# A change to a kernel

A Trainium2 kernel in raw Bass. Each change is traced through the code before it is run; then its result is given, and at the end why.

## The inputs

The reference program's inputs, by name, type and shape:

~~~text
x: float32 [3125, 128]
src: int32 [103125]
dst: int32 [103125]
edge_attr_64: float32 [103125, 64]
L0_gnn_W1: float32 [128, 128]
L0_gnn_b1: float32 [128]
L0_gnn_W2: float32 [128, 128]
L0_gnn_b2: float32 [128]
L1_gnn_W: float32 [128, 128]
L1_gnn_att: float32 [4, 32]
L2_gnn_gamma: float32 [128]
L2_gnn_beta: float32 [128]
L2_gnn_Wl: float32 [128, 256]
L2_gnn_bl: float32 [256]
L2_gnn_Wr: float32 [128, 256]
L2_gnn_br: float32 [256]
L2_gnn_att: float32 [2, 128]
L2_gnn_res_W: float32 [128, 128]
L2_gnn_bias: float32 [128]
L3_gnn_k2f_W: float32 [64, 128]
L3_gnn_Wi: float32 [128, 128]
L3_gnn_bi: float32 [128]
L3_gnn_Wj: float32 [128, 128]
L3_gnn_bj: float32 [128]
L3_gnn_res_int_W1: float32 [3, 128, 128]
L3_gnn_res_int_b1: float32 [3, 128]
L3_gnn_res_int_W2: float32 [3, 128, 128]
L3_gnn_res_int_b2: float32 [3, 128]
L3_gnn_dense_W: float32 [128, 128]
L3_gnn_dense_b: float32 [128]
L3_gnn_u: float32 [128]
L3_gnn_res_at_W1: float32 [2, 128, 128]
L3_gnn_res_at_b1: float32 [2, 128]
L3_gnn_res_at_W2: float32 [2, 128, 128]
L3_gnn_res_at_b2: float32 [2, 128]
~~~

## The kernel

This version passes the check below. Parts that the changes do not touch are left out, as marked.

~~~python
import math
from contextlib import ExitStack
import numpy as np
import concourse.bass as bass
from concourse import mybir
ALU = mybir.AluOpType
ACT = mybir.ActivationFunctionType
AX = mybir.AxisListType
F32 = mybir.dt.float32
I32 = mybir.dt.int32
BF16 = mybir.dt.bfloat16
FP16 = mybir.dt.float16
P = 128
F = 128
WIN = 20
PARTS = 3
# ... lines 17 to 20 left out
SENT = SUB - 1
RING = 4
DEEP = 6
# ... lines 24 to 27 left out
NEAR = 2.0 ** 97
CHUNK = 512
BANKS = 8
GROUP = 24
# ... lines 32 to 39 left out
def ceil_div(a, b):
    return -(-a // b)
# ... lines 42 to 45 left out
def over_tiles(eng, tiles, stages, head=1, ring=RING):
# ... lines 47 to 61 left out
def wait_count(eng, sem, count):
    if not isinstance(count, int) or count > 0:
        eng.wait_ge(sem, count)
# ... lines 65 to 69 left out
        self.tiles = ins["src_flat"].shape[0]
# ... lines 71 to 75 left out
        self.heads, self.stride, self.cells = heads, stride, heads * stride
# ... lines 77 to 87 left out
    def sem(self, name):
        s = self.ctx.enter_context(self.nc.semaphore(f"{self.name}_{name}"))
        self.sems.append(s)
        return s
# ... lines 92 to 118 left out
def load_everything(k):
    nc, ins = k.nc, k.ins
    B, T, N = k.blocks, k.tiles, k.n_nodes
    k.bank = [k.ctx.enter_context(nc.psum_tensor(f"bank{i}", [P, CHUNK], F32)) for i in range(BANKS)]
# ... lines 123 to 126 left out
    k.acc = k.sb("acc", [P, 2, N])
# ... lines 128 to 149 left out
    k.small = k.sb("small", [P, 16])
# ... lines 151 to 154 left out
    k.rows = k.wide[:, :, :].rearrange("p a n -> p (a n)")[:, 0:T * WIN]
# ... lines 156 to 214 left out
    k.sums = [nc.dram_tensor(f"sums{j}", [N + P, F], F32).ap() for j in range(SENT)]
# ... lines 216 to 220 left out
    matrices, rows, columns = (k.sb(name, [P, ins[name].shape[1]]) for name in ("matrices", "rows", "columns"))
# ... lines 222 to 225 left out
        for name, width in names:
# ... lines 227 to 342 left out
def place_windows(k):
    nc, T = k.nc, k.tiles
    with Stage(k, "windows") as st:
        placed, local = st.sem("placed"), st.sem("local")
        with st.block() as block:
            @block.vector
            def _(dve):
                dve.tensor_scalar(k.base[:, :], k.first[:, :], k.win_off[:, 0:1], None, ALU.add).then_inc(placed, 1)
                dve.wait_ge(placed, 1)
                dve.tensor_tensor(k.local[:, :].rearrange("p (t j) -> p t j", j=SUB),
                                  k.dst_f[:, :].rearrange("p (t j) -> p t j", j=SUB),
                                  k.base[:, :].unsqueeze(2).to_broadcast([P, T, SUB]),
                                  ALU.subtract).then_inc(local, 1)
# ... lines 356 to 367 left out
class Locals:
    def __init__(self, st):
        self.placed, self.local, self.limited = st.sem("placed"), st.sem("local"), st.sem("limited")
        self.turned, self.copied, self.stored = st.sem("local_turned"), st.sem("local_copied"), st.sem("local_stored")
def place(k, dve, lo):
    dve.tensor_scalar(k.base[:, :], k.first[:, :], k.win_off[:, 0:1], None, ALU.add).then_inc(lo.placed, 1)
    dve.wait_ge(lo.placed, 1)
    dve.tensor_tensor(k.local[:, :].rearrange("p (t j) -> p t j", j=SUB),
                      k.dst_f[:, :].rearrange("p (t j) -> p t j", j=SUB),
                      k.base[:, :].unsqueeze(2).to_broadcast([P, k.tiles, SUB]), ALU.subtract).then_inc(lo.local, 1)
# ... lines 378 to 388 left out
def store_locals(k, sp, lo):
    flat = k.local_rows.rearrange("t (j e) -> (t j) e", e=P)
    for b, at, n in local_blocks(k):
        sp.wait_ge(lo.copied, b + 1)
        sp.dma_start(flat[at:at + n, :], local_copies(k)[0:n, at:at + P]).then_inc(lo.stored, 16)
    sp.wait_ge(lo.stored, 16 * len(local_blocks(k)))
def choose_passes(k, n_edges):
# ... lines 396 to 398 left out
    with Stage(k, "choice") as st:
        counted, summed, step = st.sem("counted"), st.sem("summed"), st.sem("step")
        with st.block() as block:
            @block.vector
            def _(dve):
                dve.tensor_reduce(k.small[:, 0:1], k.member[:, :], AX.X, ALU.add).then_inc(counted, 1)
# ... lines 405 to 410 left out
                dve.tensor_scalar(k.rebuild_i[:, :], k.small[:, 1:2], float(1 - k.tiles), float(k.tiles),
                                  ALU.mult, ALU.add)
                dve.tensor_scalar(k.win_step[:, :], k.small[:, 1:2], float(-WIN), float(WIN), ALU.mult, ALU.add)
                dve.tensor_scalar(k.first[:, :], k.first[:, :], k.small[:, 1:2], None, ALU.mult)
            @block.tensor
            def _(pe):
                pe.wait_ge(counted, 1)
                pe.matmul(k.bank[0][:, 0:1], k.ones[:, :], k.small[:, 0:1], start=True,
# ... lines 419 to 431 left out
class Rows:
    def __init__(self, weight, bias, table, parts):
        self.weight, self.bias, self.table, self.parts = weight, bias, table, parts
        self.width = weight.shape[1]
def project(k, name, src, jobs, clears=(), residual=None, late=(), fetch=()):
    J, cs = len(jobs), chunks(k.n_nodes)
    width = jobs[0].width
    per = CHUNK // width
    units = [(lo, min(lo + per, k.blocks)) for lo in range(0, k.blocks, per)]
    U, S = len(units), RING
    split = J - 1
# ... lines 443 to 446 left out
    def columns(u):
        return (units[u][1] - units[u][0]) * width
    def rows(u, i):
        n = columns(u)
        kept = held[:, u * CHUNK:u * CHUNK + n] if jobs[i].table is not None else flat(u % S)[:, 0:n]
        return kept.rearrange("p (b f) -> p b f", f=width)
    def rest(u):
        return flat(u % S)[:, CHUNK:CHUNK + columns(u)].rearrange("p (b f) -> p b f", f=width)
    def piece(u):
        size = PARTS * CHUNK
        return pieces[:, (u % S) * size:(u % S) * size + PARTS * columns(u)].rearrange("p (b c f) -> p b c f",
                                                                                      c=PARTS, f=width)
    def bank(n):
        return k.bank[n % BANKS]
    with Stage(k, name) as st:
        ready, taken, cut1, cut2 = st.sem("ready"), st.sem("taken"), st.sem("cut1"), st.sem("cut2")
# ... lines 463 to 468 stand in the diff
            def _(pe):
                for u, (lo, hi) in enumerate(units):
                    for i, job in enumerate(jobs):
                        n = u * J + i
                        wait_count(pe, taken, n + 1 - BANKS)
                        for b in range(lo, hi):
                            mm = pe.matmul(bank(n)[:, (b - lo) * width:(b - lo + 1) * width],
                                           src[:, b * P:(b + 1) * P], job.weight, start=True, stop=True)
                        mm.then_inc(ready, 1)
                if residual is not None:
                    pe.wait_ge(taken, U * J)
                    for c, (lo, hi) in enumerate(cs):
                        pe.matmul(k.bank[c][:, 0:hi - lo], residual[0], src[:, lo:hi], start=True,
# ... lines 482 to 508 stand in the diff
                    if n < U:
                        act.wait_ge(taken, n * J + split + 1)
                        wait_count(act, stored[n % S], 16 * (n // S))
                        act.copy(piece(n)[:, :, 0, :], rows(n, split)).then_inc(rounded[0], 1)
                    if 0 <= n - 1 < U:
                        act.wait_ge(cut1, n)
                        act.copy(piece(n - 1)[:, :, 1, :], rest(n - 1)).then_inc(rounded[1], 1)
                    if n - 2 >= 0:
                        act.wait_ge(cut2, n - 1)
                        act.copy(piece(n - 2)[:, :, 2, :], rest(n - 2)).then_inc(rounded[2], 1)
                if residual is not None:
                    for c, (lo, hi) in enumerate(cs):
                        act.wait_ge(residual_ready, c + 1)
                        act.activation(residual[2][:, lo:hi], k.bank[c][:, 0:hi - lo], ACT.Identity,
# ... lines 523 to 539 stand in the diff
                    lo, hi = units[u]
                    for i, job in enumerate(jobs):
                        if job.table is not None:
                            sp.wait_ge(taken, u * J + i + 1)
                            sp.dma_start(job.table[lo * P:hi * P, :].rearrange("(b p) f -> p b f", p=P),
                                         rows(u, i)).then_inc(kept, 16)
                def store_pieces(u):
                    lo, hi = units[u]
                    sp.wait_ge(rounded[2], u + 1)
                    sp.dma_start(jobs[split].parts[lo * P:hi * P, :, :].rearrange("(b p) c f -> p b c f", p=P),
                                 piece(u)).then_inc(stored[u % S], 16)
                for to, held_in in fetch:
                    sp.dma_start(to, held_in).then_inc(fetched, 16)
                for n in range(U + 3):
                    if n < U:
# ... lines 555 to 557 left out
                wait_count(sp, kept, 16 * U * sum(job.table is not None for job in jobs))
                wait_count(sp, fetched, 16 * len(fetch))
                for i in range(S):
                    sp.wait_ge(stored[i], 16 * ceil_div(U - i, S))
def split_rows(k, name, rows, rest, parts, late=(), clears=()):
    width = rows.shape[1] // k.blocks
    groups = [(b, min(b + 5, k.blocks)) for b in range(0, k.blocks, 5)]
    G = len(groups)
    def cut(a, g):
        return a[:, groups[g][0] * width:groups[g][1] * width]
    with Stage(k, name) as st:
        rounded, left = ([st.sem(f"rounded{c}") for c in range(PARTS)],
                         [st.sem(f"left{c}") for c in range(PARTS - 1)])
        with st.block() as block:
            @block.scalar
            def _(act):
                for g in range(G):
                    act.copy(cut(parts[0], g), cut(rows, g)).then_inc(rounded[0], 1)
                for c in range(1, PARTS):
                    for g in range(G):
                        act.wait_ge(left[c - 1], g + 1)
                        act.copy(cut(parts[c], g), cut(rest, g)).then_inc(rounded[c], 1)
            @block.vector
            def _(dve):
                for c in range(PARTS - 1):
                    for g in range(G):
                        dve.wait_ge(rounded[c], g + 1)
                        if c > 0:
                            dve.wait_ge(left[c - 1], g + 1)
                        dve.tensor_tensor(cut(rest, g), cut(rows if c == 0 else rest, g), cut(parts[c], g),
                                          ALU.subtract).then_inc(left[c], 1)
            @block.sync
            def _(sp):
                for table, zeros, zeroed in clears:
                    sp.dma_start(table, zeros).then_inc(zeroed, 16)
                for landed, count in late:
                    sp.wait_ge(landed, count)
        st.sems.extend(landed for landed, count in late)
def normalise(k, name, src, dst, relu=False, weigh=None, turned=None, func=None, scale=1.0, bias=0.0, total=None):
    B, cs = k.blocks, chunks(k.n_nodes)
# ... lines 598 to 607 left out
    with Stage(k, name) as st:
# ... lines 609 to 612 left out
        turned_ready, taken, totalled = st.sem("turned_ready"), st.sem("taken"), st.sem("totalled")
        with st.block() as block:
            @block.vector
            def _(dve):
# ... lines 617 to 626 left out
                dve.tensor_tensor(apart, half_stats[:, :, 1], half_stats[:, :, 4], ALU.subtract).then_inc(step, 1)
# ... lines 628 to 658 left out
            def _(act):
                act.preload_act_table_set("sqrt_and_others")
                act.wait_ge(varied, 1)
                act.activation(root, var, ACT.Sqrt, bias=k.eps[:, 0:1], scale=1.0 / F).then_inc(rooted, 1)
                act.wait_ge(offset_ready, 1)
                for g in by_scalar:
                    at = span(g)
                    for b in range(at.start, at.stop):
                        a = act.activation(dst[:, b, :], src[:, b, :], ACT.Relu if relu else ACT.Identity,
                                           bias=offset[:, b:b + 1], scale=inverse[:, b:b + 1])
                    a.then_inc(act_normed, 1)
                if turned is not None:
                    for g, (lo, hi) in enumerate(cs):
                        act.wait_ge(turned_ready, g + 1)
                        if func is None:
                            act.copy(turned[:, lo:hi], k.bank[g][:, 0:hi - lo]).then_inc(taken, 1)
# ... lines 675 to 713 left out
def gather_sems(st, ring=RING):
# ... lines 715 to 718 left out
def repeated(k, one_pass, rows=False):
# ... lines 720 to 725 left out
def count_degrees(k):
# ... lines 727 to 747 left out
    def one_pass():
        with Stage(k, "deg") as st:
            placed, local_ready, same_ready = st.sem("placed"), st.sem("local_ready"), st.sem("same_ready")
            turned, taken, numbered, step = st.sem("turned"), st.sem("taken"), st.sem("numbered"), st.sem("step")
            group_tallied, copied = st.sem("group_tallied"), st.sem("copied")
            low_ready, high_ready, added = st.sem("low_ready"), st.sem("high_ready"), st.sem("added")
            with st.block() as block:
# ... lines 755 to 835 left out
                def _(act):
                    act.wait_ge(turned, 1)
                    for i, (at, n) in enumerate(halves):
                        last = act.copy(base_of[0:n, i:i + 1], based[0:n, i:i + 1])
# ... lines 840 to 875 left out
def over_groups(eng, tiles, lags, body):
    full, rest = tiles // GROUP, tiles % GROUP
# ... lines 878 to 972 left out
def build_counts(k, parts):
    def one_pass():
        count_cells(k)
        with Stage(k, "build") as st:
            hot_ready, counted, evicted = st.sem("hot_ready"), st.sem("counted"), st.sem("evicted")
            summed, kept, adds_begun, added = st.sem("summed"), st.sem("kept"), st.sem("adds_begun"), st.sem("added")
            stored = [st.sem(f"stored{i}") for i in range(2)]
# ... lines 980 to 1066 left out
        hot_ready, counted, evicted, stored, free = (st.sem("hot_ready"), st.sem("counted"), st.sem("evicted"),
                                                     st.sem("stored"), st.sem("free"))
# ... lines 1069 to 1093 left out
def sum_counted(k, parts):
    def one_pass():
        count_cells(k)
        rebuild_counts(k)
        with Stage(k, "counted") as st:
            loaded = [st.sem(f"loaded{i}") for i in range(2)]
            summed, kept, adds_begun, added = st.sem("summed"), st.sem("kept"), st.sem("adds_begun"), st.sem("added")
            with st.block() as block:
# ... lines 1102 to 1112 left out
                def _(pe):
                    def sums(now):
# ... lines 1115 to 1138 left out
def load_pair(k, sp, table, ends, pairs, windows, dst_loaded, win_loaded, pair):
    width = table.shape[2]
# ... lines 1141 to 1147 left out
def load_window(k, sp, table, at, dst_loaded, win_loaded, t):
    width = table.shape[2]
# ... lines 1150 to 1156 left out
def scatter_filtered(k, table):
    attr = k.ins["attr_rows"]
    last = SENT
    full = k.out.shape[0] // CHUNK
    tail = k.out.shape[0] - full * CHUNK
    joint, rows_bank = k.bank[full], k.bank[full + 1]
    m = k.acc[:, 0, :]
    def one_pass():
        load_sources(k)
        with Stage(k, "filt") as st:
# ... lines 1167 to 1188 left out
            with st.block() as block:
# ... lines 1190 to 1207 left out
                def _(pe):
                    def rows(t):
                        pe.wait_ge(onehot_t_ready, t.t + 1)
                        pe.wait_ge(win_loaded[t.slot], (t.rounds + 1) * 16)
                        wait_count(pe, msg_ready, t.t)
                        pe.sem_inc(products_begun, 1)
                        for j in range(SUB):
                            mm = pe.matmul(rows_bank[:, j * F:(j + 1) * F],
                                           k.onehot_t[t.two][:, j * P:(j + 1) * P],
                                           k.window[t.slot][:, 0:F], start=True, stop=True)
                        mm.then_inc(rows_ready, 1)
# ... lines 1219 to 1257 left out
                def _(act):
# ... lines 1259 to 1262 left out
                    def split(t):
# ... lines 1264 to 1356 left out
    repeated(k, one_pass, rows=True)
class Part:
# ... lines 1359 to 1361 left out
    def piece(self, i):
        lo = i * BATCH
        return lo, min(lo + BATCH, self.size)
    def columns(self, table):
        return table[:, bass.ds(self.first, self.size)]
class RunningMerge:
    STEPS = 9
    def __init__(self, k, st):
        self.k, self.a, self.heads, self.cells = k, k.soft1, HEADS1, k.soft1.cells
        self.planes = k.partial[:, :].rearrange("p (z t n) -> p z t n", z=2, n=WIN)
        self.new, self.change = k.best[0:1, 0:HEADS1], k.best[0:1, HEADS1:2 * HEADS1]
        self.step, self.raised, self.scaled = st.sem("m_step"), st.sem("m_raised"), st.sem("m_scaled")
        self.rescaled, self.added = st.sem("m_rescaled"), st.sem("m_added")
        self.tail_ready = st.sem("m_tail_ready")
# ... lines 1376 to 1390 left out
    def spread_piece(self, pe, part, i, bank):
        pe.wait_ge(self.step, self.at(part, 9))
        lo, hi = part.piece(i)
        pe.matmul(bank[:, 320:320 + (hi - lo) * WIN], self.a.own[:, :], self.k.factor_cells[:, lo * WIN:hi * WIN],
                  start=True, stop=True)
        return pe.matmul(bank[0:self.heads, 400:400 + (hi - lo) * WIN],
                         self.a.own[:, :].rearrange("p (h c) -> p h c", h=self.heads)[:, :, 0],
                         self.k.sum_cells[:, lo * WIN:hi * WIN], start=True, stop=True)
# ... lines 1399 to 1404 left out
    def find_change(self, dve, part):
# ... lines 1406 to 1409 left out
        dve.tensor_tensor(self.change, self.new, k.running[:, :], ALU.subtract).then_inc(self.step, 1)
        dve.wait_ge(self.step, self.at(part, 4))
        dve.tensor_copy(k.running[:, :], self.new).then_inc(self.step, 1)
    def take_best(self, dve, bank):
        k, cells, heads = self.k, self.cells, self.heads
        best, change = bank[:, 320:320 + heads], bank[:, 320 + heads:320 + 2 * heads]
        dve.tensor_tensor(k.small[0:cells, 4:4 + heads], best[0:cells, :],
                          self.a.own[:, :].rearrange("p (h c) -> p h c", h=heads)[:, :, 0], ALU.mult)
        dve.tensor_tensor(k.small[:, 8:8 + heads], change, k.head_mask[:, :], ALU.mult)
        dve.tensor_tensor(k.small[0:heads, 12:12 + heads], change[0:heads, :], k.ident[0:heads, 0:heads],
                          ALU.mult).then_inc(self.step, 1)
    def sum_best(self, dve, part):
        k, cells, heads = self.k, self.cells, self.heads
        dve.wait_ge(self.step, self.at(part, 6))
        dve.tensor_reduce(k.small[0:cells, 0:1], k.small[0:cells, 4:4 + heads], AX.X, ALU.add)
        dve.tensor_reduce(k.small[:, 1:2], k.small[:, 8:8 + heads], AX.X, ALU.add)
        dve.tensor_reduce(k.small[0:heads, 2:3], k.small[0:heads, 12:12 + heads], AX.X,
                          ALU.add).then_inc(self.step, 1)
    def spread_columns(self, dve, part):
        k, cells, n = self.k, self.cells, part.size
        dve.wait_ge(self.raised, part.g + 1)
        sums, factors = part.columns(k.weight_sum[0:cells, :]), part.columns(k.factor)
        place = self.a.place[:, :].unsqueeze(1).to_broadcast([cells, n, WIN])
        dve.tensor_tensor(sums, sums, factors, ALU.mult).then_inc(self.step, 1)
        dve.tensor_tensor(k.factor_cells[:, 0:n * WIN].rearrange("p (t n) -> p t n", n=WIN),
                          factors.unsqueeze(2).to_broadcast([cells, n, WIN]), place, ALU.mult)
        dve.wait_ge(self.step, self.at(part, 8))
        dve.tensor_tensor(k.sum_cells[:, 0:n * WIN].rearrange("p (t n) -> p t n", n=WIN),
                          sums.unsqueeze(2).to_broadcast([cells, n, WIN]), place, ALU.mult).then_inc(self.step, 1)
    def scale_piece(self, dve, part, i, bank):
        lo, hi = part.piece(i)
        tiles = bass.ds(part.first + lo, hi - lo)
        p = self.planes[:, 0, tiles, :].rearrange("p t n -> p (t n)")
        dve.tensor_tensor(p, p, bank[:, 320:320 + (hi - lo) * WIN], ALU.mult)
        dve.tensor_copy(self.planes[0:self.heads, 1, tiles, :].rearrange("p t n -> p (t n)"),
                        bank[0:self.heads, 400:400 + (hi - lo) * WIN]).then_inc(self.scaled, 1)
    def add_tiles(self, dve, part, lo, hi):
        k = self.k
        for i, at in zip(range(lo, hi), window_bases(k, dve, part.first + lo, hi - lo)):
            wait_count(dve, self.added, part.first + i)
            w = k.acc[:, :, bass.ds(at, WIN)]
            dve.tensor_tensor(w, w, self.planes[:, :, bass.ds(part.first + i, 1), :].rearrange("p z t n -> p z (t n)"),
                              ALU.add).then_inc(self.added, 1)
    def raise_change(self, act, part):
        k, cells, heads = self.k, self.cells, self.heads
        act.wait_ge(self.step, self.at(part, 7))
        act.activation(part.columns(k.factor), part.columns(k.neg_top[0:cells, :]), ACT.Exp,
                       bias=k.small[0:cells, 0:1], scale=-1.0)
        act.activation(k.small[:, 1:2], k.small[:, 1:2], ACT.Exp)
        act.activation(k.small[0:heads, 2:3], k.small[0:heads, 2:3], ACT.Exp).then_inc(self.raised, 1)
    def rescale(self, act, part, i):
        k, half = self.k, self.k.n_nodes // 2
        act.wait_ge(self.raised, part.g + 1)
        wait_count(act, self.added, part.first)
        lo = i % 2 * half
        lanes, factor = (slice(0, P), k.small[:, 1:2]) if i < 2 else (slice(0, self.heads), k.small[0:self.heads, 2:3])
        sums = k.acc[lanes, i // 2, lo:lo + half]
        act.mul(sums, sums, factor).then_inc(self.rescaled, 1)
    def beside_turn(self, pe, t, bank):
# ... lines 1469 to 1475 left out
        elif t.slot >= 9:
            self.spread_piece(pe, part, t.slot - 9, bank)
    def read_turn(self, dve, t, bank):
# ... lines 1479 to 1483 left out
        elif t.slot == 4:
            self.take_best(dve, bank)
        elif t.slot >= 9:
            self.scale_piece(dve, part, t.slot - 9, bank)
    def behind_turn(self, dve, t):
        part, past = self.of(t, 1), self.of(t, 2)
        if past is not None and t.slot < 4:
            if t.slot == 0:
                dve.wait_ge(self.scaled, 3 * past.g + 3)
                dve.wait_ge(self.rescaled, 4 * past.g + 4)
            self.add_tiles(dve, past, t.slot * ADDS, t.slot * ADDS + ADDS)
# ... lines 1495 to 1500 left out
        elif t.slot == 4:
            self.sum_best(dve, part)
        elif t.slot == 7:
            self.spread_columns(dve, part)
    def beside_keeping(self, act, t):
        part = self.of(t, 1)
        if part is None:
            return
        if t.slot == 4:
            self.raise_change(act, part)
        elif 5 <= t.slot < 9:
            self.rescale(act, part, t.slot - 5)
    def tail(self):
# ... lines 1514 to 1525 stand in the diff
        self.spread_best(pe, last, banks[1]).then_inc(self.tail_ready, 1)
        self.spread_piece(pe, last, 0, banks[0]).then_inc(self.tail_ready, 1)
# ... lines 1528 to 1534 stand in the diff
        self.find_least(dve, last)
        for i in (1, 2):
            dve.wait_ge(self.tail_ready, i)
            self.scale_piece(dve, past, i, banks[i - 1])
# ... lines 1539 to 1566 stand in the diff
    cells, heads, stride = a.cells, a.heads, a.stride
    ring, held = (DEEP + 2, DEEP + 2) if gat else (2 * DEEP, DEEP)
    pairs = [pair[:, :] for pair in k.dst_pair] + ([k.more_pair] if gat else [])
    windows = [window[:, :] for window in k.window] + (k.more_windows if gat else [])
    places = [hot[:, :] for hot in k.onehot_t] + [k.more_places if gat else k.zact[0][:, 1, :].bitcast(BF16)[:, 0:TILE]]
    def rows(t):
        if gat:
            return (k.g + k.more_g)[t.slot]
        both = k.g[t.slot // 2][:, :, :].rearrange("p j f -> p (j f)")
        return both[:, t.slot % 2 * TILE:(t.slot % 2 + 1) * TILE].rearrange("p (j f) -> p j f", f=F)
# ... lines 1577 to 1608 left out
    with Stage(k, name) as st:
# ... lines 1610 to 1616 left out
        raised_ready, turned, weight_ready = st.sem("raised_ready"), st.sem("turned"), st.sem("weight_ready")
        sums_ready, kept = st.sem("sums_ready"), st.sem("kept")
# ... lines 1619 to 1622 left out
        merge = None if gat else RunningMerge(k, st)
        with st.block() as block:
# ... lines 1625 to 1635 left out
            def _(pool):
                for n in range(k.tiles):
                    t = Tile(n, n % ring, n // ring)
                    wait_count(pool, sums_ready, n + 1 - ring)
                    gather(k, pool, table, rows(t), gathers_begun, rows_loaded, t)
            @block.tensor
            def _(pe):
                turn_locals(k, pe, lo)
                def features(t):
# ... lines 1645 to 1647 left out
                    g = rows(t)
# ... lines 1649 to 1672 left out
                def turn(t):
                    pe.wait_ge(raised_ready, t.t + 1)
                    wait_count(pe, weight_ready, t.t if gat else t.t - 1)
                    pe.sem_inc(turns_begun, 1)
                    if merge:
                        merge.beside_turn(pe, t, merge_bank(t))
# ... lines 1679 to 1681 left out
                    mm.then_inc(turned, 1)
                def turn_top(t):
                    pe.wait_ge(cells_ready, t.t + 1)
                    wait_count(pe, best, t.t)
                    wait_count(pe, top_kept, t.t)
                    pe.sem_inc(turns_begun, 1)
                    pe.matmul(top_bank(t), a.own[lanes(t), :], k.top_cells[lanes(t), :], start=True,
                              stop=True).then_inc(top_turned, 1)
# ... lines 1690 to 1695 stand in the diff
                            for h in range(heads):
                                mm = pe.matmul(sum_bank(t)[own_cells(h), :], weights(t)[:, j, own_cells(h)],
                                               g[:, j, h * F:(h + 1) * F], start=(j == 0), stop=(j == SUB - 1))
                    else:
                        for j in range(SUB):
                            mm = pe.matmul(sum_bank(t), g[:, j, :], weights(t)[:, j, :], start=(j == 0),
                                           stop=(j == SUB - 1))
                    mm.then_inc(sums_ready, 1)
                def turn_sums(t):
                    pe.wait_ge(copied, t.t + 1)
                    wait_count(pe, kept, t.t)
                    pe.sem_inc(turns_begun, 1)
                    pe.transpose(turned_bank(t), k.tile_rows[t.two][:, :],
                                 k.ident[0:cells, 0:cells]).then_inc(sums_turned, 1)
                if gat:
                    over_tiles(pe, k.tiles, [(3, scores), (1, features), (6, turn_sums), (4, turn_top), (4, turn),
# ... lines 1712 to 1718 stand in the diff
                def activate(t):
                    act.wait_ge(z_ready, t.t + 1)
                    wait_count(act, score_ready, t.t - 1)
                    if gat:
                        for h in range(a.zs):
                            act.mul(k.zact[t.two][:, h, :], z_bank(t, h)[:, :], 0.2).then_inc(slope_ready, 1)
                    else:
                        act.activation(k.zact[t.two][:, 0, :], z_bank(t, 0)[:, :], ACT.Tanh).then_inc(act_ready, 1)
                def raise_scores(t):
                    act.wait_ge(top_ready, t.t + 1)
                    wait_count(act, turned, t.t - 1)
                    act.activation(raised(t), score_bank(t), ACT.Exp, bias=k.neg_top[lanes(t), bass.ds(t.t, 1)],
# ... lines 1731 to 1735 left out
                def keep_sums(t):
# ... lines 1737 to 1742 left out
                    m.then_inc(kept, 1)
                def merge_steps(t):
                    merge.beside_keeping(act, t)
                if gat:
                    over_tiles(act, k.tiles, [(3, raise_scores), (1, activate), (5, copy_sums)], ring=ring)
                else:
                    over_tiles(act, k.tiles, [(3, raise_scores), (1, activate), (5, keep_sums),
                                              (5, merge_steps)], head=3, ring=ring)
                    merge.tail_raise(act)
            @block.vector
            def _(dve):
                place(k, dve, lo)
                dve.wait_ge(lo.limited, 1)
                if merge:
# ... lines 1757 to 1781 left out
                def edge_weights(t):
                    dve.wait_ge(turned, t.t + 1)
                    if merge:
                        if t.slot == 9 and (not isinstance(t.rounds, int) or t.rounds > 0):
                            dve.wait_ge(kept, t.rounds * ring)
                        merge.read_turn(dve, t, merge_bank(t))
                    wait_count(dve, sums_ready, t.t - 1)
                    dve.tensor_copy(k.edge_rows[t.two][:, 0:SUB * cells], weight_bank(t)).then_inc(weight_ready, 1)
                    if merge:
                        merge.behind_turn(dve, t)
                def best_of_nodes(t):
                    at = window_base(k, dve, t)
                    dve.wait_ge(top_turned, t.t + 1)
                    dve.tensor_copy(k.rows[0:heads, bass.ds(t.t * WIN, WIN)], top_bank(t)).then_inc(top_kept, 1)
                    wait_count(dve, best, t.t)
                    m = k.node_top[:, bass.ds(at, WIN)]
                    dve.tensor_tensor(m, m, top_bank(t), ALU.max).then_inc(best, 1)
                def keep_sums(t):
                    dve.wait_ge(sums_turned, t.t + 1)
                    dve.tensor_copy(a.partial[:, :, bass.ds(t.t, 1), :].rearrange("p z t n -> p z (t n)"),
                                    turned_bank(t).rearrange(
                                        "p (z c) -> p z c", z=heads)[:, :, 0:WIN]).then_inc(kept, 1)
                if gat:
                    over_tiles(dve, k.tiles, [(3, tops), (0, onehots), (6, keep_sums), (1, leaky),
# ... lines 1806 to 1813 stand in the diff
                             columns[0:a.lanes, bass.ds(g.t, n)].unsqueeze(2).to_broadcast([a.lanes, n, WIN]),
                             a.place[:, :].unsqueeze(1).to_broadcast([a.lanes, n, WIN]), ALU.mult)
def tiles_of(flat, g):
    return flat[:, bass.ds(g.t * WIN, g.size * WIN)]
def merge_gat(k):
    a, heads, cells = k.soft2, HEADS2, k.soft2.cells
    flat = k.rows[0:heads, :]
    half = GROUP // 2
    with Stage(k, "gatm") as st:
        lowered, raised, sums_ready = [st.sem(f"lowered{i}") for i in range(2)], st.sem("raised"), st.sem("sums_ready")
        spread_ready, scaled, rows_ready = st.sem("spread_ready"), st.sem("scaled"), st.sem("rows_ready")
# ... lines 1825 to 1829 left out
        def lower(eng, g, i, at):
            m = flat[:, bass.ds((g.t + i) * WIN, WIN)]
            return eng.tensor_tensor(m, m, k.node_top[:, bass.ds(at, WIN)], ALU.subtract)
        def own_tiles(g, lo, hi):
            return (0, 0) if g is None else (min(lo, g.size), min(hi, g.size))
        def lower_and_add(eng, now, past, first, last, lowered, add):
            lo, hi = own_tiles(now, first, last)
# ... lines 1837 to 1852 left out
        with st.block() as block:
            @block.vector
            def _(dve):
                def spread_and_add(now, past):
                    if past is not None:
# ... lines 1858 to 1865 left out
                        m.then_inc(scaled, 1)
# ... lines 1867 to 1869 left out
                    if past is not None:
                        dve.wait_ge(scaled, past.g + 1)
# ... lines 1872 to 1890 left out
            def _(pe):
                def spreads(now):
# ... lines 1893 to 1897 left out
                    wait_count(pe, scaled, now.g - 1)
# ... lines 1899 to 1905 left out
            def _(pool):
                def rows(now, past):
                    if past is not None:
                        pool.wait_ge(rows_ready, past.g + 1)
                    def add(i, at):
                        wait_count(pool, rows_added, past.t + i)
                        z = k.node_sum[:, bass.ds(at, WIN)]
                        pool.tensor_tensor(z, z, kept_rows(past)[:, i * WIN:(i + 1) * WIN],
                                           ALU.add).then_inc(rows_added, 1)
                    lower_and_add(pool, now, past, half, GROUP, lowered[1], add)
                over_groups(pool, k.tiles, (0, 2), rows)
                pool.wait_ge(rows_added, k.tiles)
def divide_additive(k):
    B, heads, c = k.blocks, HEADS1, F // HEADS1
    cs = chunks(k.n_nodes)
    with Stage(k, "div1") as st:
        sums_turned, step, ready, taken = st.sem("sums_turned"), st.sem("step"), st.sem("ready"), st.sem("taken")
        with st.block() as block:
            @block.tensor
            def _(pe):
# ... lines 1926 to 1929 left out
                for i, (lo, hi) in enumerate(cs):
# ... lines 1931 to 1933 left out
                    mm.then_inc(ready, 1)
            @block.vector
            def _(dve):
# ... lines 1937 to 1941 left out
                for i, (lo, hi) in enumerate(cs):
                    n = (hi - lo) // P
                    part = k.wide[:, 1, lo:hi]
                    dve.wait_ge(ready, i + 1)
                    dve.tensor_tensor(part.rearrange("p (b c) -> p b c", c=c),
                                      k.bank[i][:, 0:hi - lo].rearrange("p (b c) -> p b c", c=c),
                                      k.inverse[:, lo // P * heads:hi // P * heads].unsqueeze(2).to_broadcast(
                                          [P, n * heads, c]), ALU.mult).then_inc(taken, 1)
# ... lines 1950 to 1953 left out
def divide_gat(k):
    B, heads = k.blocks, HEADS2
    cs = chunks(k.n_nodes)
    srcs = [k.acc[:, 0, :], k.acc[:, 1, :], k.fb]
    shares = k.wide[:, 1, :]
    with Stage(k, "div2") as st:
        sums_turned, step, ready = st.sem("sums_turned"), st.sem("step"), st.sem("ready")
# ... lines 1961 to 2018 left out
def gcn_layer(k):
# ... lines 2020 to 2027 left out
    clears = [(table[0:N, :].rearrange("(b p) f -> p b f", p=P), zeros.unsqueeze(1).to_broadcast([P, B, F]), k.zeroed)
              for table in k.sums] + [(table[N:N + P, :], zeros, k.zeroed) for table in k.sums]
    split_rows(k, "parts0", own_rows, k.wide[:, 1, :], parts,
               late=[(k.rest_loaded, 16 * len(k.late_loads))], clears=clears)
# ... lines 2032 to 2035 left out
def first_convolution(k, parts):
    units = [(lo // P, hi // P) for lo, hi in chunks(k.n_nodes)]
    U = len(units)
    rows, room, sums = k.wide[:, 0, :], k.wide[:, 1, :], k.acc[:, 0, :]
    def columns(a, u):
        return a[:, units[u][0] * P:units[u][1] * P]
# ... lines 2042 to 2045 left out
    with Stage(k, "conv1") as st:
        product_ready, shifted, scaled, turned = (st.sem("product_ready"), st.sem("shifted"), st.sem("scaled"),
                                                  st.sem("turned"))
        rounded = [st.sem(f"rounded{c}") for c in range(PARTS)]
        left, kept = [st.sem(f"left{c}") for c in range(PARTS - 1)], st.sem("kept")
# ... lines 2051 to 2122 left out
def second_convolution(k):
    units = [(lo // P, hi // P) for lo, hi in chunks(k.n_nodes)]
    U = len(units)
    pooled = [u for u in range(U) if u % 2 == 1]
    direct = [u for u in range(U) if u % 2 == 0]
    logits, sums = k.wide[:, 0, :].rearrange("p (b f) -> p b f", f=F), k.acc[:, 0, :]
    top, total, inverse = k.stat, k.stat2, k.inverse[:, 0:k.blocks]
    with Stage(k, "conv2") as st:
        product_ready, shifted, topped, raised = (st.sem("product_ready"), st.sem("shifted"), st.sem("topped"),
                                                  st.sem("raised"))
        inverted, scaled, added, pool_added = st.sem("inverted"), st.sem("scaled"), st.sem("added"), st.sem("pool_added")
# ... lines 2134 to 2192 left out
def additive_layer(k):
    normalise(k, "n1", k.x, k.h, turned=k.fa, func=ACT.Relu)
    project(k, "proj", k.fa, [Rows(k.w["L1_gnn_W"][:, :], None, k.table1, k.parts1)],
            clears=[(k.acc[:, :, :], 0.0), (k.running[:, :], NEAR)], fetch=[(k.sources[:, :], k.ins["src_edges"])])
    def one_pass():
        attend(k, "add", k.soft1, k.table1, k.parts1)
    repeated(k, one_pass, rows=True)
    divide_additive(k)
def gat_layer(k):
# ... lines 2202 to 2204 left out
    normalise(k, "n2i", k.h, inner, turned=k.fa, func=ACT.Relu, scale=w["L2_gnn_gamma"][:, 0:1],
              bias=w["L2_gnn_beta"][:, 0:1], total=k.x)
    project(k, "sides", k.fa, [Rows(w["L2_gnn_Wl"][:, :], w["L2_gnn_bl"][:, :], k.table2, None),
                               Rows(w["L2_gnn_Wr"][:, :], w["L2_gnn_br"][:, :], None, k.parts2)],
            clears=[(k.acc[:, :, :], 0.0), (k.weight_sum[:, :], 0.0)], residual=(w["L2_gnn_res_W"][:, :], w["L2_gnn_bias"][:, 0:1], k.fb),
            late=[(k.node_sum, 0.0), (k.node_top, -NEAR)])
# ... lines 2211 to 2213 left out
    repeated(k, one_pass, rows=True)
    divide_gat(k)
def ssp_linear(k, name, src, weight, bias, dst, residual, scratch, keep=None):
    cs = chunks(k.n_nodes)
    low, soft = scratch
    soft = keep if keep is not None else soft
    with Stage(k, name) as st:
        folded, raised, logged, soft_ready = st.sem("folded"), st.sem("raised"), st.sem("logged"), st.sem("soft_ready")
        ready, taken = st.sem("ready"), st.sem("taken")
# ... lines 2223 to 2261 left out
        self.src, self.dst, self.residual = src, dst, residual
        self.weight, self.bias = k.w[weight][:, :], k.w[bias][:, 0:1]
def ssp_chain(k, name, layers, soft, shifted):
    cs = chunks(k.n_nodes)
# ... lines 2266 to 2268 left out
    kept = [last is None or last.residual is not None for last in lasts]
# ... lines 2270 to 2282 left out
        joined, ready, rows_ready, scaled = st.sem("joined"), st.sem("ready"), st.sem("rows_ready"), st.sem("scaled")
# ... lines 2284 to 2354 left out
def load_sources(k):
# ... lines 2356 to 2359 left out
    N = k.n_nodes
# ... lines 2361 to 2363 left out
    k.split = [pieces[:, i * 2 * F:(i + 1) * 2 * F].bitcast(BF16)[:, 0:PARTS * F].rearrange("p (c f) -> p c f", f=F)
               for i in range(2)]
    k.rest = [pieces[:, (4 + i) * F:(5 + i) * F] for i in range(2)]
# ... lines 2367 to 2389 left out
    B, units = k.blocks, [(lo // P, hi // P) for lo, hi in chunks(k.n_nodes)]
# ... lines 2391 to 2441 left out
    n, units = k.out.shape[0], [(lo // P, hi // P) for lo, hi in chunks(k.n_nodes)]
    full = n // P
    with Stage(k, "out") as st:
        turned, added, stored = st.sem("turned"), st.sem("added"), st.sem("stored")
# ... lines 2446 to 2485 left out
def kernel(**inputs):
# ... lines 2487 to 2494 left out
    blocks, tiles = ceil_div(n, P), ceil_div(n_edges, 2 * TILE) * 2
# ... lines 2496 to 2534 left out
    ins = {name: nc.dram_tensor(f"in_{name}", a.shape, _mybir.dt.from_np(a.dtype), kind="ExternalInput").ap()
# ... lines 2536 to 2540 left out
~~~

## The check

Each version is built for the chip and then run in the instruction-level simulator with its race detector on. The run must end, and the outputs must be finite and agree with the reference within bounds. A version can fail by a data race, a semaphore race, a deadlock, NaN or inf, wrong values, a read of memory that it has not written, or a refusal by the build. The simulator fills memory that was never written with NaN and refuses most reads of bytes that still belong to an earlier tile.

## Change 1, to the kernel above

~~~diff
--- before.py
+++ after.py
@@ -463,6 +463,7 @@
         rounded = [st.sem(f"rounded{c}") for c in range(PARTS)]
         stored, kept = [st.sem(f"stored{i}") for i in range(S)], st.sem("kept")
         residual_ready, residual_taken, cleared = st.sem("residual_ready"), st.sem("residual_taken"), st.sem("cleared")
+        pool_cleared = st.sem("pool_cleared")
         fetched = st.sem("fetched")
         with st.block() as block:
             @block.tensor
@@ -482,27 +483,27 @@
                                   stop=True).then_inc(residual_ready, 1)
             @block.vector
             def _(dve):
-                for ap, value in clears:
-                    dve.memset(ap, value).then_inc(cleared, 1)
-                for u in range(U):
-                    for i, job in enumerate(jobs):
-                        n = u * J + i
-                        dve.wait_ge(ready, n + 1)
-                        if job.table is None:
-                            wait_count(dve, cut1, u + 1 - S)
-                        got = bank(n)[:, 0:columns(u)].rearrange("p (b f) -> p b f", f=width)
-                        if job.bias is None:
-                            dve.tensor_copy(rows(u, i), got).then_inc(taken, 1)
-                        else:
-                            dve.tensor_tensor(rows(u, i), got, job.bias.unsqueeze(1).to_broadcast(
-                                [P, units[u][1] - units[u][0], width]), ALU.add).then_inc(taken, 1)
+                for n in range(U + 2):
+                    if n < U:
+                        for i, job in enumerate(jobs):
+                            dve.wait_ge(ready, n * J + i + 1)
+                            if job.table is None:
+                                wait_count(dve, cut1, n + 1 - S)
+                            got = bank(n * J + i)[:, 0:columns(n)].rearrange("p (b f) -> p b f", f=width)
+                            if job.bias is None:
+                                dve.tensor_copy(rows(n, i), got).then_inc(taken, 1)
+                            else:
+                                dve.tensor_tensor(rows(n, i), got, job.bias.unsqueeze(1).to_broadcast(
+                                    [P, units[n][1] - units[n][0], width]), ALU.add).then_inc(taken, 1)
+                    if n - 2 >= 0:
+                        dve.wait_ge(rounded[1], n - 1)
+                        dve.tensor_tensor(rest(n - 2), rest(n - 2), piece(n - 2)[:, :, 1, :],
+                                          ALU.subtract).then_inc(cut2, 1)
                 if residual is not None:
                     dve.wait_ge(residual_ready, len(cs))
-                    for i in range(S):
-                        dve.wait_ge(stored[i], 16 * ceil_div(U - i, S))
-                for ap, value in late:
+                for ap, value in late[0::2]:
                     dve.memset(ap, value).then_inc(cleared, 1)
-                wait_count(dve, cleared, len(clears) + len(late))
+                wait_count(dve, cleared, len(late[0::2]))
             @block.scalar
             def _(act):
                 for n in range(U + 2):
@@ -523,17 +524,19 @@
                                        bias=residual[1]).then_inc(residual_taken, 1)
             @block.gpsimd
             def _(pool):
-                for n in range(U + 1):
-                    if n < U:
-                        pool.wait_ge(rounded[0], n + 1)
-                        wait_count(pool, rounded[2], n + 1 - S)
-                        pool.tensor_tensor(rest(n), rows(n, split), piece(n)[:, :, 0, :],
-                                           ALU.subtract).then_inc(cut1, 1)
-                    if n > 0:
-                        pool.wait_ge(rounded[1], n)
-                        pool.tensor_tensor(rest(n - 1), rest(n - 1), piece(n - 1)[:, :, 1, :],
-                                           ALU.subtract).then_inc(cut2, 1)
-                pool.wait_ge(cut2, U)
+                for ap, value in clears:
+                    pool.memset(ap, value).then_inc(pool_cleared, 1)
+                for n in range(U):
+                    pool.wait_ge(rounded[0], n + 1)
+                    wait_count(pool, rounded[2], n + 1 - S)
+                    pool.tensor_tensor(rest(n), rows(n, split), piece(n)[:, :, 0, :], ALU.subtract).then_inc(cut1, 1)
+                if late[1::2]:
+                    pool.wait_ge(ready, U * J)
+                    wait_count(pool, residual_ready, 0 if residual is None else len(cs))
+                for ap, value in late[1::2]:
+                    pool.memset(ap, value).then_inc(pool_cleared, 1)
+                pool.wait_ge(cut1, U)
+                wait_count(pool, pool_cleared, len(clears) + len(late[1::2]))
             @block.sync
             def _(sp):
                 def store_rows(u):
@@ -1514,12 +1517,14 @@
         last = self.parts() - 1
         assert self.k.tiles - last * 2 * DEEP == 10
         return Part(self.k, last - 1), Part(self.k, last)
-    def tail_turns(self, pe, weight_ready):
+    def finish_spreads(self, pe, t):
+        if isinstance(t.t, int) and t.t == self.k.tiles - 1:
+            past, last = self.tail()
+            for i in (1, 2):
+                self.spread_piece(pe, past, i, self.k.bank[3 + i][:, :]).then_inc(self.tail_ready, 1)
+    def tail_turns(self, pe):
         past, last = self.tail()
         banks = [self.k.bank[4][:, :], self.k.bank[5][:, :]]
-        pe.wait_ge(weight_ready, self.k.tiles)
-        self.spread_piece(pe, past, 1, banks[0]).then_inc(self.tail_ready, 1)
-        self.spread_piece(pe, past, 2, banks[1]).then_inc(self.tail_ready, 1)
         pe.wait_ge(self.scaled, 3 * past.g + 2)
         self.turn_least(pe, last, banks[0]).then_inc(self.tail_ready, 1)
         pe.wait_ge(self.scaled, 3 * past.g + 3)
@@ -1528,7 +1533,7 @@
         self.spread_piece(pe, last, 1, banks[1]).then_inc(self.tail_ready, 1)
         pe.wait_ge(self.scaled, 3 * last.g + 1)
         self.spread_piece(pe, last, 2, banks[0]).then_inc(self.tail_ready, 1)
-    def tail_reads(self, dve):
+    def tail_reads(self, dve, kept):
         k = self.k
         past, last = self.tail()
         banks = [k.bank[4][:, :], k.bank[5][:, :]]
@@ -1539,28 +1544,29 @@
         dve.wait_ge(self.tail_ready, 3)
         self.take_least(dve, banks[0])
         self.find_change(dve, last)
-        dve.wait_ge(self.scaled, 3 * past.g + 3)
-        dve.wait_ge(self.rescaled, 4 * past.g + 4)
-        self.add_tiles(dve, past, 0, DEEP)
         dve.wait_ge(self.tail_ready, 4)
         self.take_best(dve, banks[1])
+        dve.wait_ge(self.rescaled, 4 * past.g + 4)
         self.sum_best(dve, last)
+        dve.wait_ge(self.scaled, 3 * past.g + 3)
+        self.add_tiles(dve, past, 0, DEEP)
+        self.spread_columns(dve, last)
         self.add_tiles(dve, past, DEEP, past.size)
-        self.spread_columns(dve, last)
         dve.wait_ge(self.added, last.first)
-        sums = k.acc[0:self.heads, 1, :]
         dve.tensor_scalar(k.acc[:, 0, :], k.acc[:, 0, :], k.small[:, 1:2], None, ALU.mult).then_inc(self.rescaled, 1)
-        dve.tensor_scalar(sums, sums, k.small[0:self.heads, 2:3], None, ALU.mult).then_inc(self.rescaled, 1)
+        dve.wait_ge(kept, k.tiles)
         for i in range(3):
             dve.wait_ge(self.tail_ready, 5 + i)
             self.scale_piece(dve, last, i, banks[i % 2])
         dve.wait_ge(self.scaled, 3 * last.g + 3)
-        dve.wait_ge(self.rescaled, 4 * last.g + 2)
+        dve.wait_ge(self.rescaled, 4 * last.g + 3)
         self.add_tiles(dve, last, 0, last.size)
         dve.wait_ge(self.added, k.tiles)
     def tail_raise(self, act):
         past, last = self.tail()
         self.raise_change(act, last)
+        self.rescale(act, last, 2)
+        self.rescale(act, last, 3)
 def attend(k, name, a, table, table_dst):
     gat = a.zs > 1
     width = F * a.zs
@@ -1690,6 +1696,8 @@
                 def sums(t):
                     pe.wait_ge(weight_ready, t.t + 1)
                     wait_count(pe, copied if gat else kept, t.t if gat else t.t - 1)
+                    if merge:
+                        merge.finish_spreads(pe, t)
                     g = rows(t)
                     if gat:
                         for j in range(SUB):
@@ -1712,7 +1720,7 @@
                                              (5, sums)], ring=ring)
                 else:
                     over_tiles(pe, k.tiles, [(3, scores), (1, features), (4, turn), (5, sums)], head=3, ring=ring)
-                    merge.tail_turns(pe, weight_ready)
+                    merge.tail_turns(pe)
             @block.scalar
             def _(act):
                 copy_locals(k, act, lo)
@@ -1806,8 +1814,7 @@
                                               (4, best_of_nodes), (4, edge_weights)], ring=ring)
                 else:
                     over_tiles(dve, k.tiles, [(0, onehots), (3, tops), (4, edge_weights)], head=3, ring=ring)
-                    dve.wait_ge(kept, k.tiles)
-                    merge.tail_reads(dve)
+                    merge.tail_reads(dve, kept)
 def scale_columns(k, dve, a, out, columns, g):
     n = g.size
     return dve.tensor_tensor(out[0:a.lanes, 0:n * WIN].rearrange("p (t n) -> p t n", n=WIN),
~~~

### Trace

1. Hunks in order.
 - `project`: new semaphore `pool_cleared`.
 - DVE: the `clears` memsets leave. The `cut2` subtraction arrives, two trips behind. The `stored` waits before `late` leave. Only `late[0::2]` is cleared here.
 - Pool: `clears` first, then `cut1` only, then `late[1::2]`.
 - `RunningMerge`: spreads 1 and 2 of the past part move from `tail_turns` into `finish_spreads`, banks 4 and 5, `tail_ready`.
 - `tail_reads`: reordered, with the `kept` wait moved inside and the `rescaled` target going from +2 to +3.
 - `tail_raise`: gains `rescale(last, 2)` and `rescale(last, 3)`.
 - `attend`: PE `sums` calls `finish_spreads`, and the call sites change.

2. `rest` in the cut chain, S=4. Unit 0: ACT writes piece 0 (`rounded[0]`=1), Pool writes `rest(0)` (`cut1`=1), ACT at n=1 copies it to piece 1 (`rounded[1]`=1), and DVE at n=2 waits for `rounded[1]`>=1 before subtracting in place (`cut2`=1). ACT at n=2 waits for `cut2`>=1. Each handover has a semaphore, so Pool's write reaches DVE through ACT.

3. Ring reuse at unit 4. Pool waits `rounded[2]`>=1 before writing `rest(4)` in slot 0, and that copy followed `cut2`=1. DVE writes `rows(4, split)` only after `cut1`>=1 where the slot holds rows. ACT's overwrite of `piece(4)` waits `stored[0]`>=16, whose store followed `rounded[2]`>=1. DVE's read of piece 1 of unit 0 came before `cut2`=1. Nothing is left unordered.

4. Can the new DVE wait close a cycle? DVE trip n needs `rounded[1]`>=n-1, which ACT gives on trip n-1. That ACT trip needs `taken` for unit n-1 (DVE trip n-1) and `cut1`>=n-1 (Pool trip n-2). ACT's earlier `cut2` wait on trip n-2 asks n-3, given by DVE on trip n-2. On the last trip, n=U+1, DVE waits `rounded[1]`>=U, which ACT gave on trip U. The chain only points backward.

5. `clears` on Pool. For the additive layer these are `k.acc` and `k.running`; for GAT, `k.acc` and `k.weight_sum`. The old memsets also started with no wait, and these contents must outlive the stage. Both are ordinary fp32 fills, `acc` comes from `k.sb` and so is SBUF, and Pool may write it. The final wait asks `len(clears) + len(late[1::2])`: 2 for additive, 3 for GAT. DVE's `cleared` asks 0 and then 1. The counts agree.

6. `late` in GAT: DVE clears `node_sum`, Pool clears `node_top`. PE's reads of `src` end before `residual_ready`=len(cs), and both engines wait for that. Does either buffer share bytes with `flat` or `pieces`? The removed loop on `stored[i]` would have protected such sharing. After the change ACT may still be copying piece 2 and SP may still be storing when the memsets start. The allocations of `node_sum`, `node_top`, `flat` and `pieces` are left out, so this stays the largest open point. SP itself still waits for all `stored` before the stage ends.

7. Tail shape. `tail` asserts 10 tiles in the last part, so the last tile has slot 9. There piece 0 of the past part is spread and scaled, leaving `scaled`=3·past.g+1. Pieces 1 and 2 remain.

8. `finish_spreads` at the last tile follows `weight_ready`>=tiles. DVE reads the merge bank in `read_turn` ahead of the weight copy that increments `weight_ready`, so the earlier reads of merge columns are past. The spreads write columns 320:480 of banks 4 and 5, as before. They need step `at(past, 9)`, which DVE made at slot 7. Is `t.t` an int for the last tile? The body of `over_tiles` is left out. The last tile trails by lag 5 in the drain, where constants are natural, since the code already tests `isinstance(t.rounds, int)`.

9. Does DVE now read banks 4 and 5 while PE writes `sum_bank` in one of them? The map of `sum_bank` is left out. Old PE code wrote spreads into 4 and 5 without waiting for the last `kept`, while ACT could still read `sum_bank`. A shared bank would already have collided there for at least one parity, so separate banks fit best.

10. `kept` moved later. Scaling pieces 1 and 2 of the past part touches planes of tiles below `last.first`. The slot-9 wait `kept`>=`t.rounds * ring` is 12·last.g, so those planes are complete. Planes of the last part are scaled only after `dve.wait_ge(kept, k.tiles)`.

11. Tail banks. `tail_ready` 1 and 2 are the moved spreads. PE waits `scaled`+2 before `turn_least` in bank 4 and +3 before `spread_best` in bank 5. The spreads of last wait step `at(last, 9)`, beyond `take_least` and `take_best`. The third waits `scaled`>=3·last.g+1 before reusing bank 4. DVE asks 5, 6 and 7. Counts and banks match.

12. Column reuse in `small`. `sum_best` overwrites 0:3, of which ACT's past rescales read columns 1 and 2. `rescaled`>=4·past.g+4 now stands before `sum_best`, so that is ordered. `take_best` writes only columns 4 to 15.

13. Steps of last: `take_best` makes 6, `sum_best` waits 6 and makes 7, ACT's `raise_change` waits 7, `spread_columns` waits `raised` and makes 8 and 9. DVE's first six adds need `scaled`+3 and the past rescales. `spread_columns` overwrites `factor_cells` after `tail_ready`=2, so PE has finished reading it. `weight_sum` is safe too, because `raised` for last follows every ACT `raise_scores` in ACT's FIFO.

14. ACT's new rescales. i=2 and i=3 take `acc[0:heads, 1, ...]`, the two halves. They wait `added`>=`last.first`, all past adds. DVE scales `acc[:, 0, :]`, a disjoint plane. One DVE and two ACT increments give 4·last.g+3, the value waited on before adding last. The older wait at 4·last.g finished before any of these three could fire, so no different increment can meet it. No cycle: ACT needs past adds, and those do not need its new increments.

15. Weighing: semaphore totals and cut order close. The riskiest new access is the pair of `late` memsets without `stored`. `residual_ready` is seen to guard them, and no printed line shows an overlap with the ring. The tail is held by `dve.wait_ge(self.rescaled, 4 * last.g + 3)`. The forecast is a pass, with a data race at `late` as the main alternative.

Verdict before the run: it passes the check (chance of passing: 66 in 100).

### Result

The version passed the check.

## Why change 1 passed

A near version failed with a data race:

~~~text
RaceCondition: Single-core race (core 0)
WRITE(small) without proper synchronization with prior op READ(small) which is Activation instruction #2084, but this WRITE is only synchronized with Activation instructions through #2078.
Prior Instruction I-17340 : ACT Activation wait:S[add_m_added]>=180 out=[dt.float32@acc_set+4800:[[6400, 4], [1, 1600]]] in=[dt.float32@acc_set+4800:[[6400, 4], [1, 1600]], 0, dt.float32@small_set+2:[[16, 4], [1, 1]], 0] func=ActivationFunctionType.Identity  update:S[add_m_rescaled]++1
[cut]
~~~

From that version to this one:

~~~diff
--- before.py
+++ after.py
@@ -1547,7 +1547,7 @@
         dve.wait_ge(self.tail_ready, 4)
         self.take_best(dve, banks[1])
+        dve.wait_ge(self.rescaled, 4 * past.g + 4)
         self.sum_best(dve, last)
         dve.wait_ge(self.scaled, 3 * past.g + 3)
-        dve.wait_ge(self.rescaled, 4 * past.g + 4)
         self.add_tiles(dve, past, 0, DEEP)
         self.spread_columns(dve, last)
~~~

The tightest place is `small[:, 0:3]`. For the past part, ACT's `rescale` multiplies `acc` by `k.small[:, 1:2]` and `k.small[0:self.heads, 2:3]`. For the last part, DVE's `sum_best` reduces into those same columns. `dve.wait_ge(self.rescaled, 4 * past.g + 4)`, placed before `self.sum_best(dve, last)`, keeps the write behind all four rescales. `take_best` may stay ahead of it, because it writes only columns 4 to 15.

The near version had that wait after `sum_best`. Its message names the unprotected reader: an ACT instruction that waits `add_m_added`>=180, reads `small_set+2` on 4 partitions and increments `add_m_rescaled`. It covers `acc_set+4800` for 1600 columns, which is the second half of plane 1, so it is `rescale` with i=3. With 12 tiles per part, 180 is `past.first` and `past.g` is 15, so the wait asks for 64. The writer is cut from the message; it is likely the third reduce of `sum_best`, into `small[0:heads, 2:3]`.

The rule is that a write on one engine must wait for another engine's earlier read of the same bytes. The message applies it, and the Trainium skill's overview calls unsynchronised concurrent access to the same memory a real hazard. In the kernel before the change, `dve.wait_ge(self.rescaled, 4 * past.g + 4)` stood before `self.add_tiles(dve, past, 0, DEEP)`, itself ahead of `sum_best`.

The trace in hindsight. The forecast was right. Step 12 decided it: it named the columns, the ACT readers and the wait now standing before `sum_best`, which is exactly the near version's fault. 

Recounted with 202 tiles: the slot-9 wait asks 192, the past rescales end at 64, and the final wait asks 67.

Steps 6 and 9 rested on left-out buffer and bank maps, step 8 on the unseen body of `over_tiles`, and step 13 on the left-out end of `raise_scores` for `weight_sum`. The pass shows that the simulator reported no race from the `late` memsets or from banks 4 and 5. It does not show why, and nothing was run on a chip.

To carry over. When a reordering moves a write to a small shared scratch column ahead of other work, list every other engine's reads of that column from the previous round, and check that the wait on their completion still stands before the write.
